# Causal half-block Gram matmuls in the projections phase, with PSUM column tiling, a zeroed accumulator and a three-part Gram store

A Trainium2 kernel in raw Bass, reviewed for correctness before it was run.

## The reference

~~~python
import numpy as np
import jax
import jax.numpy as jnp
def _softmax(x, axis=-1):
    return jax.nn.softmax(x, axis=axis)
def _gelu(x):
    return jax.nn.gelu(x, approximate=True)
def _silu(x):
    return jax.nn.silu(x)
def _sigmoid(x):
    return jax.nn.sigmoid(x)
def _layernorm(x, axis=-1, eps=1e-05):
    m = jnp.mean(x, axis=axis, keepdims=True)
    v = jnp.var(x, axis=axis, keepdims=True)
    return (x - m) / jnp.sqrt(v + eps)
def _scatter_add(tgt, idx, src, axis=0):
    return tgt.at[idx].add(src)
def _segment_sum(src, seg, n):
    return jax.ops.segment_sum(src, seg, n)
kernel_name = 'mk_decoder_postln_d1_seqx_r8_016e7c'
def setup_inputs(seed: int=0):
    np.random.seed(seed)
    _w = jnp.asarray
    def _rec_inputs():
        import jax
        import jax.numpy as jnp
        _rk = jax.random.key(seed)
        x = 0.0003765 + 1 * jax.random.normal(jax.random.fold_in(_rk, 1), (16, 128, 256), jnp.float32)
        _lenS = 128 - jax.random.randint(jax.random.fold_in(_rk, 7), (16,), 0, max(1, 128 // 4) + 1, jnp.int32)
        _lenS2 = 128 - jax.random.randint(jax.random.fold_in(_rk, 8), (16,), 0, max(1, 128 // 4) + 1, jnp.int32)
        _ctx_2048P = jax.random.normal(jax.random.fold_in(_rk, 11), (16, 16, 256), jnp.float32)
        _ctx_2048c = jax.random.dirichlet(jax.random.fold_in(_rk, 511), 0.3 * jnp.ones((16,), jnp.float32), (16, 128))
        _ctx_2048t = jnp.einsum('bsk,bkd->bsd', _ctx_2048c, _ctx_2048P)
        _ctx_2048t = _ctx_2048t * jax.lax.rsqrt(jnp.mean(jnp.square(_ctx_2048t)) + 1e-12) * 0.953939
        ctx_2048 = -0.000292821 + 1.00034 * (_ctx_2048t + 0.3 * jax.random.normal(jax.random.fold_in(_rk, 611), (16, 128, 256), jnp.float32))
        return (x, ctx_2048)
    x, ctx_2048 = _rec_inputs()
    def _L0_attn_setup():
        import jax, jax.numpy as jnp
        import numpy as np
        B, S, HID = (1, 128, 256)
        H, DQK, DV = (16, 128, 128)
        K = 4
        SCALE = DQK ** (-0.5)
        def _dwconv_causal(x_btc, wk, bk, seq):
            y = jax.lax.conv_general_dilated(x_btc.transpose(0, 2, 1), wk, (1,), [(K - 1, K - 1)], dimension_numbers=('NCH', 'OIH', 'NCH'), feature_group_count=wk.shape[0])
            return (y[:, :, :seq] + bk[None, :, None]).transpose(0, 2, 1)
        def _kda_forward(x, Wq, Wk, Wv, Wa, ba, Wb, bb, Wg, Wo, qc_w, qc_b, kc_w, kc_b, vc_w, vc_b, ln_g, ln_b):
            Bb, Ss, _ = x.shape
            q = x @ Wq.T
            k = x @ Wk.T
            v = x @ Wv.T
            q = jax.nn.silu(_dwconv_causal(q, qc_w, qc_b, Ss))
            k = jax.nn.silu(_dwconv_causal(k, kc_w, kc_b, Ss))
            v = jax.nn.silu(_dwconv_causal(v, vc_w, vc_b, Ss))
            q = q.reshape(Bb, Ss, H, DQK)
            k = k.reshape(Bb, Ss, H, DQK) * SCALE
            v = v.reshape(Bb, Ss, H, DV)
            a = jax.nn.sigmoid(x @ Wa.T + ba).reshape(Bb, Ss, H, DV)
            beta = jax.nn.sigmoid(x @ Wb.T + bb)
            def step(St, inp):
                kt, qt, vt, at, bt = inp
                Sk = jnp.einsum('bhij,bhj->bhi', St, kt)
                err = Sk - vt
                Sn = at[..., None] * St - (bt[..., None] * err)[..., None] * kt[:, :, None, :]
                ot = jnp.einsum('bhij,bhj->bhi', Sn, qt)
                return (Sn, ot)
            tfirst = lambda u: u.transpose(1, 0, 2, 3)
            S0 = jnp.zeros((Bb, H, DV, DQK), x.dtype)
            _, outs = jax.lax.scan(step, S0, (tfirst(k), tfirst(q), tfirst(v), tfirst(a), beta.transpose(1, 0, 2)))
            out = outs.transpose(1, 0, 2, 3)
            mu = out.mean(-1, keepdims=True)
            var = out.var(-1, keepdims=True)
            o = (out - mu) * jax.lax.rsqrt(var + 1e-05) * ln_g + ln_b
            g = jax.nn.sigmoid(x @ Wg.T).reshape(Bb, Ss, H, DV)
            o = (o * g).reshape(Bb, Ss, H * DV)
            return o @ Wo.T
        key = jax.random.key(seed)
        ks = jax.random.split(key, 12)
        w = lambda i, shape, sc=0.02: jax.random.normal(ks[i], shape, jnp.float32) * sc
        return dict(x=jax.random.normal(ks[0], (B, S, HID), jnp.float32), Wq=w(1, (H * DQK, HID)), Wk=w(2, (H * DQK, HID)), Wv=w(3, (H * DV, HID)), Wa=w(4, (H * DV, HID)), ba=jnp.zeros((H * DV,), jnp.float32), Wb=w(5, (H, HID)), bb=jnp.zeros((H,), jnp.float32), Wg=w(6, (H * DV, HID)), Wo=w(7, (HID, H * DV)), qc_w=w(8, (H * DQK, 1, K), 0.2), qc_b=jnp.zeros((H * DQK,), jnp.float32), kc_w=w(9, (H * DQK, 1, K), 0.2), kc_b=jnp.zeros((H * DQK,), jnp.float32), vc_w=w(10, (H * DV, 1, K), 0.2), vc_b=jnp.zeros((H * DV,), jnp.float32), ln_g=jnp.ones((DV,), jnp.float32), ln_b=jnp.zeros((DV,), jnp.float32))
    _L0_attn_all = _L0_attn_setup()
    _L0_attn_in = {k: v for k, v in _L0_attn_all.items() if k in ('Wq', 'Wk', 'Wv', 'Wa', 'ba', 'Wb', 'bb', 'Wg', 'Wo', 'qc_w', 'qc_b', 'kc_w', 'kc_b', 'vc_w', 'vc_b', 'ln_g', 'ln_b')}
    del _L0_attn_all
    def _L0_xattn_setup():
        import jax, jax.numpy as jnp
        import numpy as np
        key = jax.random.key(seed)
        k1, k2, k3, k4, k5 = jax.random.split(key, 5)
        B, D_MODEL, L = (2, 128, 256)
        HEAD_DIM = 8
        H = D_MODEL // HEAD_DIM
        return {'k': jax.random.normal(k1, (B, D_MODEL, L), dtype=jnp.float32), 'v': jax.random.normal(k2, (B, D_MODEL, L), dtype=jnp.float32), 'q': jax.random.normal(k3, (B, D_MODEL, L), dtype=jnp.float32), 'ssm_kernel': jax.random.normal(k4, (H, L), dtype=jnp.float32), 'D': jax.random.normal(k5, (H,), dtype=jnp.float32), 'head_dim': HEAD_DIM}
    _L0_xattn_all = _L0_xattn_setup()
    _L0_xattn_in = {k: v for k, v in _L0_xattn_all.items() if k in ('ssm_kernel', 'D')}
    del _L0_xattn_all
    def _L0_ffn_setup():
        import jax, jax.numpy as jnp
        import numpy as np
        TOP_K = 6
        N_GROUP = 8
        TOPK_GROUP = 3
        CAPACITY = 96
        RSF = 1.0
        key = jax.random.key(seed)
        ks = jax.random.split(key, 8)
        B, S, H = (1, 512, 256)
        E, M = (64, 176)
        MS = 352
        sc = 0.02
        return {'hidden_states': jax.random.normal(ks[0], (B, S, H), jnp.float32), 'gate_weight': jax.random.normal(ks[1], (E, H), jnp.float32) * sc, 'Wg': jax.random.normal(ks[2], (E, M, H), jnp.float32) * sc, 'Wu': jax.random.normal(ks[3], (E, M, H), jnp.float32) * sc, 'Wd': jax.random.normal(ks[4], (E, H, M), jnp.float32) * sc, 'Sg': jax.random.normal(ks[5], (MS, H), jnp.float32) * sc, 'Su': jax.random.normal(ks[6], (MS, H), jnp.float32) * sc, 'Sd': jax.random.normal(ks[7], (H, MS), jnp.float32) * sc}
    _L0_ffn_all = _L0_ffn_setup()
    _L0_ffn_in = {k: v for k, v in _L0_ffn_all.items() if k in ('gate_weight', 'Wg', 'Wu', 'Wd', 'Sg', 'Su', 'Sd')}
    del _L0_ffn_all
    return {'x': x, 'ctx_2048': ctx_2048, 'L0_attn_Wq': _L0_attn_in['Wq'], 'L0_attn_Wk': _L0_attn_in['Wk'], 'L0_attn_Wv': _L0_attn_in['Wv'], 'L0_attn_Wa': _L0_attn_in['Wa'], 'L0_attn_ba': _L0_attn_in['ba'], 'L0_attn_Wb': _L0_attn_in['Wb'], 'L0_attn_bb': _L0_attn_in['bb'], 'L0_attn_Wg': _L0_attn_in['Wg'], 'L0_attn_Wo': _L0_attn_in['Wo'], 'L0_attn_qc_w': _L0_attn_in['qc_w'], 'L0_attn_qc_b': _L0_attn_in['qc_b'], 'L0_attn_kc_w': _L0_attn_in['kc_w'], 'L0_attn_kc_b': _L0_attn_in['kc_b'], 'L0_attn_vc_w': _L0_attn_in['vc_w'], 'L0_attn_vc_b': _L0_attn_in['vc_b'], 'L0_attn_ln_g': _L0_attn_in['ln_g'], 'L0_attn_ln_b': _L0_attn_in['ln_b'], 'L0_xattn_ssm_kernel': _L0_xattn_in['ssm_kernel'], 'L0_xattn_D': _L0_xattn_in['D'], 'L0_ffn_gate_weight': _L0_ffn_in['gate_weight'], 'L0_ffn_Wg': _L0_ffn_in['Wg'], 'L0_ffn_Wu': _L0_ffn_in['Wu'], 'L0_ffn_Wd': _L0_ffn_in['Wd'], 'L0_ffn_Sg': _L0_ffn_in['Sg'], 'L0_ffn_Su': _L0_ffn_in['Su'], 'L0_ffn_Sd': _L0_ffn_in['Sd']}
def reference(x, ctx_2048, L0_attn_Wq, L0_attn_Wk, L0_attn_Wv, L0_attn_Wa, L0_attn_ba, L0_attn_Wb, L0_attn_bb, L0_attn_Wg, L0_attn_Wo, L0_attn_qc_w, L0_attn_qc_b, L0_attn_kc_w, L0_attn_kc_b, L0_attn_vc_w, L0_attn_vc_b, L0_attn_ln_g, L0_attn_ln_b, L0_xattn_ssm_kernel, L0_xattn_D, L0_ffn_gate_weight, L0_ffn_Wg, L0_ffn_Wu, L0_ffn_Wd, L0_ffn_Sg, L0_ffn_Su, L0_ffn_Sd):
    import jax
    import jax.numpy as jnp
    def _L0_attn_ref(x, Wq, Wk, Wv, Wa, ba, Wb, bb, Wg, Wo, qc_w, qc_b, kc_w, kc_b, vc_w, vc_b, ln_g, ln_b):
        import jax, jax.numpy as jnp
        import numpy as np
        B, S, HID = (1, 128, 256)
        H, DQK, DV = (16, 128, 128)
        K = 4
        SCALE = DQK ** (-0.5)
        def _dwconv_causal(x_btc, wk, bk, seq):
            y = jax.lax.conv_general_dilated(x_btc.transpose(0, 2, 1), wk, (1,), [(K - 1, K - 1)], dimension_numbers=('NCH', 'OIH', 'NCH'), feature_group_count=wk.shape[0])
            return (y[:, :, :seq] + bk[None, :, None]).transpose(0, 2, 1)
        def _kda_forward(x, Wq, Wk, Wv, Wa, ba, Wb, bb, Wg, Wo, qc_w, qc_b, kc_w, kc_b, vc_w, vc_b, ln_g, ln_b):
            Bb, Ss, _ = x.shape
            q = x @ Wq.T
            k = x @ Wk.T
            v = x @ Wv.T
            q = jax.nn.silu(_dwconv_causal(q, qc_w, qc_b, Ss))
            k = jax.nn.silu(_dwconv_causal(k, kc_w, kc_b, Ss))
            v = jax.nn.silu(_dwconv_causal(v, vc_w, vc_b, Ss))
            q = q.reshape(Bb, Ss, H, DQK)
            k = k.reshape(Bb, Ss, H, DQK) * SCALE
            v = v.reshape(Bb, Ss, H, DV)
            a = jax.nn.sigmoid(x @ Wa.T + ba).reshape(Bb, Ss, H, DV)
            beta = jax.nn.sigmoid(x @ Wb.T + bb)
            def step(St, inp):
                kt, qt, vt, at, bt = inp
                Sk = jnp.einsum('bhij,bhj->bhi', St, kt)
                err = Sk - vt
                Sn = at[..., None] * St - (bt[..., None] * err)[..., None] * kt[:, :, None, :]
                ot = jnp.einsum('bhij,bhj->bhi', Sn, qt)
                return (Sn, ot)
            tfirst = lambda u: u.transpose(1, 0, 2, 3)
            S0 = jnp.zeros((Bb, H, DV, DQK), x.dtype)
            _, outs = jax.lax.scan(step, S0, (tfirst(k), tfirst(q), tfirst(v), tfirst(a), beta.transpose(1, 0, 2)))
            out = outs.transpose(1, 0, 2, 3)
            mu = out.mean(-1, keepdims=True)
            var = out.var(-1, keepdims=True)
            o = (out - mu) * jax.lax.rsqrt(var + 1e-05) * ln_g + ln_b
            g = jax.nn.sigmoid(x @ Wg.T).reshape(Bb, Ss, H, DV)
            o = (o * g).reshape(Bb, Ss, H * DV)
            return o @ Wo.T
        return _kda_forward(x, Wq, Wk, Wv, Wa, ba, Wb, bb, Wg, Wo, qc_w, qc_b, kc_w, kc_b, vc_w, vc_b, ln_g, ln_b)
    def _L0_xattn_ref(k, v, q, ssm_kernel, D, head_dim):
        import jax, jax.numpy as jnp
        import numpy as np
        B, HD, L = k.shape
        H = HD // head_dim
        fft_size = 2 * L
        k_ = k.reshape(B, H, head_dim, L)
        v_ = v.reshape(B, H, head_dim, L)
        q_ = q.reshape(B, H, head_dim, L)
        kv = jnp.einsum('bhil,bhjl->bijhl', k_, v_)
        kv_f = jnp.fft.rfft(kv, n=fft_size)
        kernel_f = jnp.fft.rfft(ssm_kernel, n=fft_size)
        y = jnp.fft.irfft(kv_f * kernel_f, n=fft_size)[..., :L]
        out = y + kv * D[None, None, None, :, None]
        out = jnp.einsum('bijhl,bhil->bjhl', out, q_)
        out = jnp.transpose(out, (0, 2, 1, 3)).reshape(B, H * head_dim, L)
        return out.astype(k.dtype)
    def _L0_ffn_ref(hidden_states, gate_weight, Wg, Wu, Wd, Sg, Su, Sd):
        import jax, jax.numpy as jnp
        import numpy as np
        TOP_K = 6
        N_GROUP = 8
        TOPK_GROUP = 3
        CAPACITY = 96
        RSF = 1.0
        B, S, H = hidden_states.shape
        E, M, _ = Wg.shape
        K, NG, TG, C = (TOP_K, N_GROUP, TOPK_GROUP, CAPACITY)
        x = hidden_states.reshape(-1, H)
        T = x.shape[0]
        logits = x.astype(jnp.float32) @ gate_weight.astype(jnp.float32).T
        scores = jax.nn.softmax(logits, axis=-1)
        group_scores = scores.reshape(T, NG, E // NG).max(axis=-1)
        _, gidx = jax.lax.top_k(group_scores, TG)
        gmask = jnp.zeros((T, NG), scores.dtype).at[jnp.arange(T)[:, None], gidx].set(1.0)
        smask = jnp.repeat(gmask, E // NG, axis=1)
        tmp_scores = jnp.where(smask > 0, scores, 0.0)
        topk_w, topk_i = jax.lax.top_k(tmp_scores, K)
        topk_w = topk_w * RSF
        flat = topk_i.reshape(-1)
        oh = jax.nn.one_hot(flat, E, dtype=jnp.int32)
        pos = jnp.sum(jnp.cumsum(oh, axis=0) * oh, axis=-1) - 1
        slot = flat * C + jnp.minimum(pos, C - 1)
        tok = jnp.arange(T * K) // K
        buf = jnp.zeros((E * C, H), x.dtype).at[slot].set(x[tok]).reshape(E, C, H)
        g = jnp.einsum('ech,emh->ecm', buf, Wg)
        u = jnp.einsum('ech,emh->ecm', buf, Wu)
        out = jnp.einsum('ecm,ehm->ech', jax.nn.silu(g) * u, Wd).reshape(E * C, H)
        yk = out[slot].reshape(T, K, H)
        y = jnp.sum(yk * topk_w[..., None].astype(yk.dtype), axis=1)
        shared = jax.nn.silu(x @ Sg.T) * (x @ Su.T) @ Sd.T
        return (y + shared).reshape(B, S, H)
    x = _layernorm(x + _L0_attn_ref(x, L0_attn_Wq, L0_attn_Wk, L0_attn_Wv, L0_attn_Wa, L0_attn_ba, L0_attn_Wb, L0_attn_bb, L0_attn_Wg, L0_attn_Wo, L0_attn_qc_w, L0_attn_qc_b, L0_attn_kc_w, L0_attn_kc_b, L0_attn_vc_w, L0_attn_vc_b, L0_attn_ln_g, L0_attn_ln_b), axis=-1)
    x = _layernorm(x + _L0_xattn_ref(ctx_2048, ctx_2048, x, L0_xattn_ssm_kernel, L0_xattn_D, 8), axis=-1)
    x = _layernorm(x + _L0_ffn_ref(x, L0_ffn_gate_weight, L0_ffn_Wg, L0_ffn_Wu, L0_ffn_Wd, L0_ffn_Sg, L0_ffn_Su, L0_ffn_Sd), axis=-1)
    return x
_drawn_inputs = setup_inputs
def setup_inputs(seed=0):
    import zlib
    import numpy as np
    out = dict(_drawn_inputs(seed))
    spreads = {'L0_attn_ba': (0.0, 0.8),
     'L0_attn_bb': (0.0, 0.8),
     'L0_attn_qc_b': (0.0, 0.1),
     'L0_attn_kc_b': (0.0, 0.1),
     'L0_attn_vc_b': (0.0, 0.1),
     'L0_attn_ln_g': (1.0, 0.6),
     'L0_attn_ln_b': (0.0, 0.1)}
    factors = {'L0_attn_Wa': 8.0,
     'L0_attn_Wb': 6.697,
     'L0_attn_Wg': 4.806,
     'L0_ffn_gate_weight': 8.0,
     'L0_ffn_Wg': 8.0,
     'L0_ffn_Wu': 8.0,
     'L0_ffn_Wd': 8.0,
     'L0_ffn_Sg': 2.891,
     'L0_ffn_Su': 2.846,
     'L0_ffn_Sd': 2.855}
    for name, (base, spread) in spreads.items():
        noise = np.random.default_rng([zlib.crc32(name.encode()), seed]).standard_normal(out[name].shape)
        drawn = base * np.exp(spread * noise) if base else spread * noise
        out[name] = jnp.asarray(drawn.astype(out[name].dtype))
    for name, factor in factors.items():
        out[name] = (out[name] * factor).astype(out[name].dtype)
    return out
~~~

## The kernel before

This version passed the check below.

Parts that the change does not touch are left out, as marked.

~~~python
from contextlib import ExitStack
import concourse.bass as bass
import numpy as np
from concourse import mybir
FP32 = mybir.dt.float32
BF16 = mybir.dt.bfloat16
INT32 = mybir.dt.int32
UINT32 = mybir.dt.uint32
ALU = mybir.AluOpType
ACT = mybir.ActivationFunctionType
AXIS_X = mybir.AxisListType.X
P = 128
B, T, D = 16, 128, 256
H, DH = 16, 128
KT = D // P
TOK = B * T
TAPS = 4
EPS = 1e-5
DMA = 16
PAD = 8
C = 16
NCHUNK = T // C
HK, HD2 = 16, 8
E, M, TOPK, GROUPS, TOPG, CAP = 64, 176, 6, 8, 3, 96
MS = 352
MS_PARTS = [(0, 128), (128, 128), (256, 96)]
ROW = D + E
SUMS = 3
class Pool:
    def __init__(self, nc, ctx):
        self.nc, self.ctx, self.sems = nc, ctx, []
    def sb(self, name, shape, dt=FP32):
        return self.ctx.enter_context(self.nc.sbuf_tensor(name, shape, dt))
    def ps(self, name, shape):
        return self.ctx.enter_context(self.nc.psum_tensor(name, shape, FP32))
    def sem(self, name, num=None):
        self.sems.append(self.ctx.enter_context(self.nc.semaphore(name, num)))
        return self.sems[-1]
def clear(nc, sems):
    numbers = sorted(s.num for s in sems)
    assert numbers == list(range(numbers[0], numbers[-1] + 1))
    with nc.Block() as block:
        @block.sync
        def _(sp):
            sp.sem_clear(range(numbers[0], numbers[-1] + 1))
def projections(nc, xT, w_heads, waT, ba, wbT, bb_col, bb_row, a_dram, bv_dram, gram_dram, beta_dram):
    QB = 4
    NQ = B // QB
    KINDS = 3
    UNITS = NQ * KINDS
    K_SCALE, Q_SCALE = 1.0 / DH, float(DH) ** -0.5
    SET = 4
    SETS = H // SET
    with ExitStack() as ctx:
        m = Pool(nc, ctx)
        x_sb = m.sb("p1_x", [P, KT, TOK])
        head_sb = [m.sb(f"p1_w{i}", [P, KT * KINDS * P + KINDS * (TAPS + 1)]) for i in range(2)]
        w_sb = [t[:, 0:KT * KINDS * P].rearrange("p (k s c) -> p k s c", k=KT, s=KINDS) for t in head_sb]
        par = [t[:, KT * KINDS * P:].rearrange("p (s x) -> p s x", s=KINDS) for t in head_sb]
        wa_sb = m.sb("p1_wa", [P, KT, H * P])
        ba_sb, ba_part, ba_sel = (m.sb(f"p1_ba{n}", [3, H * P]) for n in ("", "_part", "_sel"))
        ba_low, ba_parts = (m.sb(f"p1_ba_{n}", [3, H * P], BF16) for n in ("low", "parts"))
        ones3 = m.sb("p1_ones3", [3, P], BF16)
        wb_sb = m.sb("p1_wb", [P, KT, H])
        bbc_sb = m.sb("p1_bbc", [H, 1])
        bbr_sb = m.sb("p1_bbr", [1, H])
        ones = m.sb("p1_ones", [1, P])
        ident = m.sb("p1_ident", [P, P])
        beta_t = m.sb("p1_beta_t", [P, B, H])
        beta_h = m.sb("p1_beta_h", [H, TOK])
        y = [m.sb(f"p1_y{i}", [P, QB * T]) for i in range(4)]
        sig = [m.sb(f"p1_sig{i}", [P, QB * T]) for i in range(2)]
        kq = [m.sb(f"p1_kq{i}", [P, QB, 2, T]) for i in range(2)]
        v = [m.sb(f"p1_v{i}", [P, QB, T]) for i in range(2)]
        gram = [m.sb(f"p1_gram{i}", [P, QB, NCHUNK, 2, C]) for i in range(2)]
        bv = [m.sb(f"p1_bv{i}", [P, QB, P]) for i in range(2)]
        dec = [m.sb(f"p1_dec{i}", [P, SET, P]) for i in range(2)]
        ps_proj = [m.ps(f"p1_ps_proj{i}", [P, QB * T]) for i in range(4)]
        ps_gram = m.ps("p1_ps_gram", [P, QB, 2 * T])
        ps_v = m.ps("p1_ps_v", [P, QB, P])
        ps_a = m.ps("p1_ps_a", [P, SET, P])
        w_loaded = [m.sem(f"p1_w_loaded{i}") for i in range(2)]
        consts = m.sem("p1_consts")
        wa_loaded = m.sem("p1_wa_loaded")
        made = m.sem("p1_made")
        split = m.sem("p1_split")
        SPLIT = 10
        beta_mm = m.sem("p1_beta_mm")
        beta_sig = m.sem("p1_beta_sig")
        beta_out = m.sem("p1_beta_out")
        proj_done = m.sem("p1_proj_done")
        y_init = m.sem("p1_y_init")
        tap = m.sem("p1_tap")
        conv_done = m.sem("p1_conv_done")
        sig_done = m.sem("p1_sig_done")
        silu_done = m.sem("p1_silu_done")
        gram_done = m.sem("p1_gram_done")
        a_done = m.sem("p1_a_done")
        gram_k_cp, gram_q_cp = m.sem("p1_gram_k_cp"), m.sem("p1_gram_q_cp")
        bv_cp = m.sem("p1_bv_cp")
        a_cp = m.sem("p1_a_cp")
        gram_out, bv_out, a_out = ([m.sem(f"p1_{n}_out{i}") for i in range(2)] for n in ("gram", "bv", "a"))
        block = ctx.enter_context(nc.Block())
        def last_head(hs, j):
            return isinstance(hs, int) and (hs, j) == (SETS - 1, SET - 1)
# ... lines 106 to 110 left out
        def _(sp):
            sp.dma_start(x_sb[:], xT.rearrange("(k p) t -> p k t", p=P)).then_inc(consts, DMA)
            sp.dma_start(wb_sb[:], wbT.rearrange("(k p) h -> p k h", p=P)).then_inc(consts, DMA)
            sp.dma_start(bbc_sb[:], bb_col).then_inc(consts, DMA)
            sp.dma_start(bbr_sb[:], bb_row).then_inc(consts, DMA)
            sp.dma_start(ba_sb[:], ba.broadcast_to([3, H * P])).then_inc(consts, DMA)
            sp.dma_start(wa_sb[:], waT.rearrange("(k p) c -> p k c", p=P)).then_inc(wa_loaded, DMA)
            sp.wait_ge(beta_sig, 2)
            sp.dma_start(beta_dram.rearrange("b h t -> h b t"),
                         beta_h[:].rearrange("h (b t) -> h b t", b=B)).then_inc(beta_out, DMA)
            with sp.Fori(0, SETS) as hs:
                for j in range(SET):
                    h = hs * SET + j
                    for n in range(NQ):
                        i = n % 2
                        at = hs * (SET * NQ) + j * NQ + n + 1
                        b0 = n * QB
                        sp.wait_ge(a_cp, at)
                        sp.dma_start(a_dram[j * NQ + n, bass.ds(hs * SET, SET), :, :].rearrange("h t i -> t h i"),
                                     dec[i][:]).then_inc(a_out[i], DMA)
                        sp.wait_ge(bv_cp, at)
                        sp.dma_start(bv_dram[b0:b0 + QB, bass.ds(h, 1), :, :].rearrange("b h t i -> t (b h) i"),
                                     bv[i][:]).then_inc(bv_out[i], DMA)
                        sp.wait_ge(gram_k_cp, at)
                        sp.wait_ge(gram_q_cp, at)
                        sp.dma_start(gram_dram[b0:b0 + QB, :, :, bass.ds(h, 1), :].rearrange("b c t h e -> t (b c) (h e)"),
                                     gram[i][:].rearrange("p b c s e -> p (b c) (s e)")).then_inc(gram_out[i], DMA)
            sp.wait_ge(beta_out, DMA)
            for i in range(2):
                sp.wait_ge(a_out[i], DMA * H * NQ // 2)
            for i in range(2):
                sp.wait_ge(bv_out[i], DMA * H * NQ // 2)
            for i in range(2):
                sp.wait_ge(gram_out[i], DMA * H * NQ // 2)
        @block.gpsimd
        def _(pool):
            nc.gpsimd.memset(ones[:], 1.0).then_inc(made, 1)
            nc.gpsimd.memset(ones3[:], 1.0).then_inc(made, 1)
            nc.gpsimd.memset(ident[:], 0.0).then_inc(made, 1)
            pool.wait_ge(made, 3)
            nc.gpsimd.affine_select(out=ident[:], in_=ident[:], compare_op=ALU.not_equal, fill=1.0, base=0,
                                    pattern=[[-1, P]], channel_multiplier=1).then_inc(made, 1)
            for j in range(2):
                pool.dma_start(head_sb[j][:], w_heads[j]).then_inc(w_loaded[j], DMA)
            with pool.Fori(0, SETS) as hs:
                for j in range(SET):
                    for u in range(UNITS):
                        n, kind = divmod(u, KINDS)
                        at = hs * (SET * UNITS) + j * UNITS + u + 1
                        pool.wait_ge(sig_done, at)
                        if j or n >= 2:
                            pool.wait_ge(gram_done, hs * (SET * NQ) + j * NQ + n - 1)
                        dst = v[n % 2][:].rearrange("p b t -> p b t") if kind == 2 else kq[n % 2][:, :, kind, :]
                        nc.gpsimd.tensor_tensor(out=dst, in0=y[u % 4][:].rearrange("p (b t) -> p b t", b=QB),
                                                in1=sig[u % 2][:].rearrange("p (b t) -> p b t", b=QB),
                                                op=ALU.mult).then_inc(silu_done, 1)
                    pool.wait_ge(proj_done, hs * (SET * UNITS) + (j + 1) * UNITS)
                    pool.wait_ge(conv_done, hs * (SET * UNITS) + (j + 1) * UNITS)
                    pool.dma_start(head_sb[j % 2][:], w_heads[bass.ds((hs * SET + (j + 2)) % H, 1)]
                                   .rearrange("a p x -> p (a x)")).then_inc(w_loaded[j % 2], DMA)
            for j in range(2):
                pool.wait_ge(w_loaded[j], DMA * (H // 2 + 1))
        @block.tensor
        def _(pe):
            pe.wait_ge(consts, DMA * 5)
            pe.wait_ge(made, 4)
            for q in range(NQ):
                for k in range(KT):
                    nc.tensor.matmul(ps_proj[q][0:H, :], wb_sb[:, k, :], x_sb[:, k, q * 512:(q + 1) * 512],
                                     start=(k == 0), stop=(k == KT - 1))
            for b in range(B):
                for k in range(KT):
                    nc.tensor.matmul(ps_gram[:, 0, b * H:(b + 1) * H],
                                     x_sb[:, k, b * T:(b + 1) * T], wb_sb[:, k, :], start=(k == 0), stop=False)
                last = nc.tensor.matmul(ps_gram[:, 0, b * H:(b + 1) * H], ones[:], bbr_sb[:], start=False, stop=True)
            last.then_inc(beta_mm, 1)
            pe.wait_ge(beta_sig, 2)
            pe.wait_ge(split, SPLIT)
            def project(hs, j, n):
                for kind in range(KINDS):
                    u = n * KINDS + kind
                    if not first_units(hs, j, u):
                        pe.wait_ge(conv_done, hs * (SET * UNITS) + j * UNITS + u - 3)
                    for k in range(KT):
                        last = nc.tensor.matmul(ps_proj[u % 4][:], w_sb[j % 2][:, k, kind, :],
                                                x_sb[:, k, n * 512:(n + 1) * 512], start=(k == 0), stop=(k == KT - 1))
                    last.then_inc(proj_done, 1)
            def decays(hs, j, n):
                pe.wait_ge(a_cp, hs * (SET * NQ) + j * NQ + n)
                t0 = (j * NQ + n) * T
                heads = bass.ds(hs * (SET * P), SET * P)
                for k in range(KT):
                    nc.tensor.matmul(ps_a[:].rearrange("p h i -> p (h i)"), x_sb[:, k, t0:t0 + T], wa_sb[:, k, heads],
                                     start=(k == 0), stop=False)
                nc.tensor.matmul(ps_a[:].rearrange("p h i -> p (h i)"), ones3[:], ba_parts[:, heads],
                                 start=False, stop=True).then_inc(a_done, 1)
            def grams(hs, j, n):
                at = hs * (SET * NQ) + j * NQ + n
                pe.wait_ge(silu_done, hs * (SET * UNITS) + j * UNITS + (n + 1) * KINDS)
                pe.wait_ge(gram_k_cp, at)
                pe.wait_ge(gram_q_cp, at)
                pe.wait_ge(bv_cp, at)
                for b in range(QB):
                    nc.tensor.matmul(ps_gram[:, b, :], kq[n % 2][:, b, 0, :],
                                     kq[n % 2][:, b, :, :].rearrange("p s t -> p (s t)"), start=True, stop=True)
                for b in range(QB):
                    last = nc.tensor.transpose(ps_v[:, b, :], v[n % 2][:, b, :], ident[:])
                last.then_inc(gram_done, 1)
            def head(hs, j):
                for n in range(NQ):
                    if n + 1 < NQ:
                        project(hs, j, n + 1)
                    elif not last_head(hs, j):
                        nhs, nj = next_head(hs, j)
                        pe.wait_ge(w_loaded[nj % 2], nhs * (SET // 2 * DMA) + (nj // 2 + 1) * DMA)
                        project(nhs, nj, 0)
                    decays(hs, j, n)
                    grams(hs, j, n)
            pe.wait_ge(w_loaded[0], DMA)
            project(0, 0, 0)
            pe.wait_ge(wa_loaded, DMA)
            with pe.Fori(0, SETS - 1) as hs:
                for j in range(SET):
# ... lines 234 to 237 left out
        def _(act):
            act.wait_ge(beta_mm, 1)
            for q in range(NQ):
                last = nc.scalar.activation(beta_h[:, q * 512:(q + 1) * 512], ps_proj[q][0:H, :], ACT.Sigmoid,
                                            bias=bbc_sb[:, 0:1])
            last.then_inc(beta_sig, 1)
            nc.scalar.activation(beta_t[:].rearrange("p b h -> p (b h)"), ps_gram[:, 0, :], ACT.Sigmoid).then_inc(beta_sig, 1)
            def first_tap(hs, j, u):
                h = hs * 2 + j
# ... lines 247 to 250 left out
                    act.wait_ge(silu_done, at - 3)
                nc.scalar.activation(y[u % 4][:], ps_proj[u % 4][:], ACT.Identity,
                                     bias=par[j % 2][:, kind, TAPS:TAPS + 1],
                                     scale=par[j % 2][:, kind, TAPS - 1:TAPS]).then_inc(y_init, 1)
            def sigmoid(hs, j, u):
                at = hs * (SET * UNITS) + j * UNITS + u
                act.wait_ge(conv_done, at + 1)
                if j or u >= 2:
                    act.wait_ge(silu_done, at - 1)
                else:
                    act.wait_ge(silu_done, hs * (SET * UNITS))
                nc.scalar.activation(sig[u % 2][:], y[u % 4][:], ACT.Sigmoid).then_inc(sig_done, 1)
            def copies(hs, j, n):
                at = hs * (SET * NQ) + j * NQ + n
                i = n % 2
                act.wait_ge(a_out[i], hs * (SET * NQ // 2 * DMA) + (j * NQ + n) // 2 * DMA)
                act.wait_ge(a_done, at + 1)
                nc.scalar.activation(dec[i][:], ps_a[:], ACT.Sigmoid).then_inc(a_cp, 1)
                act.wait_ge(gram_out[i], hs * (SET * NQ // 2 * DMA) + (j * NQ + n) // 2 * DMA)
                act.wait_ge(gram_done, at + 1)
                for half, scale, done in ((0, K_SCALE, gram_k_cp), (1, Q_SCALE, gram_q_cp)):
                    nc.scalar.activation(gram[i][:, :, :, half, :],
                                         ps_gram[:, :, half * T:(half + 1) * T].rearrange("p b (c s) -> p b c s", c=NCHUNK),
                                         ACT.Copy, scale=scale).then_inc(done, 1)
            def head(hs, j):
                for n in range(NQ):
                    for kind in range(KINDS):
                        sigmoid(hs, j, n * KINDS + kind)
                        if n + 1 < NQ:
                            first_tap(hs, j, (n + 1) * KINDS + kind)
                        elif not last_head(hs, j):
                            first_tap(*next_head(hs, j), kind)
                    copies(hs, j, n)
            for kind in range(KINDS):
                first_tap(0, 0, kind)
            with act.Fori(0, SETS - 1) as hs:
                for j in range(SET):
                    head(hs, j)
            for j in range(SET):
                head(SETS - 1, j)
        @block.vector
        def _(dve):
            dve.wait_ge(consts, DMA * 5)
            dve.wait_ge(made, 4)
            at = 0
            def then(ins):
                nonlocal at
                at += 1
                ins.then_inc(split, 1)
                dve.wait_ge(split, at)
            for part in range(3):
                if part < 2:
                    then(nc.vector.tensor_copy(ba_low[:], ba_sb[:]))
                    then(nc.vector.tensor_copy(ba_part[:], ba_low[:]))
                    piece = ba_part
                else:
                    piece = ba_sb
                mine = ident[0:3, part:part + 1]
                if part == 0:
                    then(nc.vector.tensor_scalar(ba_sel[:], piece[:], mine, None, ALU.mult))
                else:
                    then(nc.vector.scalar_tensor_tensor(out=ba_sel[:], in0=piece[:], scalar=mine, in1=ba_sel[:],
                                                        op0=ALU.mult, op1=ALU.add))
                if part < 2:
                    then(nc.vector.tensor_tensor(out=ba_sb[:], in0=ba_sb[:], in1=ba_part[:], op=ALU.subtract))
            then(nc.vector.tensor_copy(ba_parts[:], ba_sel[:]))
            assert at == SPLIT, at
            dve.wait_ge(beta_sig, 2)
            def conv(hs, j, u):
                kind = u % KINDS
                at = hs * (SET * UNITS) + j * UNITS + u
                dve.wait_ge(y_init, at + 1)
                yv = y[u % 4][:].rearrange("p (b t) -> p b t", b=QB)
                pv = ps_proj[u % 4][:].rearrange("p (b t) -> p b t", b=QB)
                for s in range(1, TAPS):
                    if s > 1:
# ... lines 327 to 332 left out
            def head(hs, j):
                for n in range(NQ):
                    for kind in range(KINDS):
                        if n + 1 < NQ:
                            conv(hs, j, (n + 1) * KINDS + kind)
                        elif not last_head(hs, j):
                            conv(*next_head(hs, j), kind)
                    at = hs * (SET * NQ) + j * NQ + n
                    dve.wait_ge(gram_done, at + 1)
                    dve.wait_ge(bv_out[n % 2], hs * (SET * NQ // 2 * DMA) + (j * NQ + n) // 2 * DMA)
                    for b in range(QB):
                        last = nc.vector.tensor_scalar(
                            bv[n % 2][:, b, :], ps_v[:, b, :],
                            beta_t[:, n * QB + b, bass.ds(hs * SET + j, 1)], None, ALU.mult)
                    last.then_inc(bv_cp, 1)
            for kind in range(KINDS):
# ... lines 349 to 360 left out
def recurrence(nc, late, last_out, xT, wgT, woT, a_dram, bv_dram, gram_dram, beta_dram, hist_dram, sums_dram, o_dram):
    GR = 2
    BG = B // GR
    HU = H // 2
    UB = H // HU
    UNITS = BG * UB
    NTURN = 3
    QUADS = HU // 4
    HALF = C // 2
    OLD = T - 2 * C
    ROUNDS = NCHUNK - 1
    PIECE = 2 * C
    LEAVES = GR * NCHUNK
    NZ = 2
    NS = 2
    ZB = BG // 2
    PAIRS = HALF * (HALF + 1) // 2
    DO = 4
    NDO = 2
    NW = 2
    BANKS = 4
    CHAINS = 4
    CLEARED = 5 + 2 * NTURN
    UNITS_AFTER = (0, 0, 1, 2, 2, 2, 3, 3)
    UNITS_NEAR = UNITS - sum(UNITS_AFTER)
    with ExitStack() as ctx:
# ... lines 387 to 394 left out
        pp = m.sb("p2_pp", [P, HALF, DH])
        turned = [m.sb(f"p2_turned{i}", [C + OLD, HU, DH]) for i in range(NTURN)]
        gcol = [m.sb(f"p2_gcol{i}", [C + OLD, HU, 2 * C]) for i in range(NTURN)]
        sums = [m.sb(f"p2_sums{i}", [P, UB * QUADS, DH]) for i in range(NS)]
# ... lines 399 to 406 left out
        NN = 2
# ... lines 408 to 432 left out
        hist_done = [m.sem(f"p2_hist_done{g}") for g in range(GR)]
        kept = [m.sem(f"p2_kept{g}") for g in range(GR)]
        turned_in = [m.sem(f"p2_turned_in{i}") for i in range(NTURN)]
        mm_done = m.sem("p2_mm_done")
# ... lines 437 to 446 left out
        MIDDLE = 2 + 1 + HALF + 1 + 2
        HALF_STEPS = [sum(step_ops(half, k) + scale_ops(half, k) for k in range(HALF)) for half in range(2)]
        STEPS = sum(HALF_STEPS) + MIDDLE + 1
# ... lines 450 to 466 left out
        def loads(n):
            return sum(3 if x % UNITS < NTURN else 2 for x in range(n % NTURN, n + 1, NTURN))
        def seq_rows(dram, g, t0, n):
            return dram[g * BG:(g + 1) * BG, :, bass.ds(t0, n), :].rearrange("b h t i -> (b h) t i")
        @block.vector
        def _(dve):
            for g in range(GR):
                nc.vector.memset(zo[g][:], 0.0).then_inc(zo_zero, 1)
            def leaf(c, g):
# ... lines 476 to 489 left out
                def add_scaled(acc, row, scalar):
                    return done(nc.vector.scalar_tensor_tensor(out=acc, in0=row, scalar=scalar, in1=acc,
                                                               op0=ALU.mult, op1=ALU.add))
                def gram(half, r, s):
                    return gd[g][:, half * HALF + r, s:s + 1]
                dve.wait_ge(lo_in, c * (GR * DMA) + (g + 1) * DMA)
# ... lines 496 to 500 left out
                def step(half, k, p_at, w_at, u_at):
# ... lines 502 to 522 left out
                    for r in range(k):
                        if k >= CHAINS and r % 2:
                            after(side_at)
                            if r == 1:
                                side_at = done(nc.vector.tensor_scalar(side, old[:, r, :], gram(half, r, s), None, ALU.mult))
                            else:
                                side_at = add_scaled(side, old[:, r, :], gram(half, r, s))
                        else:
                            after(z_at)
                            z_at = add_scaled(z, old[:, r, :], gram(half, r, s))
                    if k >= CHAINS:
                        after(max(z_at, side_at))
                        z_at = add(z, z, side)
                    after(max(z_at, w_at))
                    u_at = done(nc.vector.scalar_tensor_tensor(
                        out=new[:, k, :], in0=z, scalar=beta[g][:, s:s + 1], in1=w[g][:, 1 + s, :],
                        op0=ALU.mult, op1=ALU.subtract, reverse1=True))
                    assert base + u_at == rows_at(at, s), (u_at, rows_at(at, s) - base)
                    return p_at, w_at, u_at
                p_at = w_at = u_at = o_at = 0
                for k in range(HALF):
                    p_at, w_at, u_at = step(0, k, p_at, w_at, u_at)
                    if k % 4 == 3:
                        after(p_at)
                        if k == HALF - 1:
                            after(u_at)
                            dve.sem_inc(half_done, 1)
                        rows = slice(k - 3, k + 1)
                        o_at = mul(zo[g][:, 1, rows, :], zo[g][:, 1, rows, :], pp[:, rows, :])
                        assert base + o_at == scaled_at(at, k // 4)
                after(o_at)
# ... lines 554 to 564 left out
                if 0 < c < ROUNDS:
                    after(d_at)
                    dve.wait_ge(kept[g], c * 2)
                    for r0, rows in pieces(c):
                        nc.vector.tensor_tensor(out=hist[g][:, r0:r0 + rows], in0=hist[g][:, r0:r0 + rows],
                                                in1=zo[g][:, 0, 0:1, :].broadcast_to([P, rows, DH]),
                                                op=ALU.mult).then_inc(hist_done[g], 1)
# ... lines 572 to 602 left out
        def _(pool):
# ... lines 604 to 630 left out
            def load_sums(at):
                c, g = divmod(at, GR)
                pool.wait_ge(o_out[g], (c + 1) * DMA)
                if c + 1 < ROUNDS:
                    pool.wait_ge(kept[g], (c + 1) * 2)
                for half in range(2):
                    seqs = slice(half * ZB * H, (half + 1) * ZB * H)
# ... lines 638 to 640 left out
            def store_u(at):
                c, g = divmod(at, GR)
                for half, rows in ((0, zo[g][:, 0, 1:1 + HALF, :]), (1, w[g][:, 1 + HALF:, :])):
                    r0 = c * C + half * HALF
                    pool.dma_start(hist_dram[g, r0:r0 + HALF].rearrange("r p i -> p r i"), rows).then_inc(u_saved[g], DMA)
            load_half(0, 0)
            load_gram(0, 0)
# ... lines 648 to 660 left out
            for i in range(NTURN):
                nc.gpsimd.memset(turned[i][:], 0.0).then_inc(cleared, 1)
                nc.gpsimd.memset(gcol[i][:], 0.0).then_inc(cleared, 1)
            pool.wait_ge(cleared, CLEARED)
            for at in range(LEAVES):
# ... lines 666 to 678 left out
                if c < ROUNDS:
                    pool.wait_ge(u_saved[g], (c + 1) * 2 * DMA)
                    if c + 1 < ROUNDS:
                        pool.wait_ge(kept[g], (c + 1) * 2)
                    pool.wait_ge(pair_mm, (at + 1) * 2 * PAIRS)
                    for i in range(2):
# ... lines 685 to 688 left out
        def _(sp):
# ... lines 690 to 692 left out
            for at in range(ROUNDS * GR):
# ... lines 694 to 696 left out
                def load_columns(u):
                    n = at * UNITS + u
                    b, h0 = u // UB, u % UB * HU
                    if n >= NTURN:
                        sp.wait_ge(mm_done, n - NTURN + 1)
                    sp.dma_start(gcol[n % NTURN][0:rows], gram_dram[g * BG + b, c + 1, 0:rows, h0:h0 + HU]).then_inc(
                        turned_in[n % NTURN], DMA)
                def load_rows(u, r0, r1):
                    n = at * UNITS + u
                    sp.dma_start(turned[n % NTURN][r0:r1], hist_dram[g, r0:r1, u * HU:(u + 1) * HU]).then_inc(
                        turned_in[n % NTURN], DMA)
                for j, (r0, n) in enumerate(pieces(c)):
# ... lines 709 to 731 left out
        def _(pe):
# ... lines 733 to 765 left out
            def own_rows(at, s):
# ... lines 767 to 778 left out
                if s % 4 == 3:
                    pe.wait_ge(step_done, scaled_at(at, s // 4))
                    nc.tensor.matmul(ps_o[s // 4 % 2][:].rearrange("p s i -> p (s i)"), ident[:],
                                     zo[g][:, 1, s - 3:s + 1, :].rearrange("p s i -> p (s i)"),
                                     start=False, stop=True).then_inc(o_bank, 1)
            for at in range(LEAVES):
                units = UNITS if 0 < at <= ROUNDS * GR else 0
# ... lines 786 to 802 left out
        def _(act):
# ... lines 804 to 847 left out
            def keep(at):
                c, g = divmod(at, GR)
                act.wait_ge(leaf_done, at + 1)
                nc.scalar.copy(hist[g][:, c * C:c * C + HALF, :], zo[g][:, 0, 1:1 + HALF, :]).then_inc(kept[g], 1)
                nc.scalar.copy(hist[g][:, c * C + HALF:(c + 1) * C, :], w[g][:, 1 + HALF:, :]).then_inc(kept[g], 1)
            made = 0
            near_blocks(0)
# ... lines 855 to 905 left out
MOMENT_STEPS = 7
def attention_out(nc, late, last_out, x, o_dram, ln_g, ln_b, x1_dram, x1T_dram):
    PB = 2
    PAIRS = B // PB
    HEADS4 = H // 4
    with ExitStack() as ctx:
# ... lines 912 to 951 left out
        NORM_STEPS = PB * (H + MOMENT_STEPS + H - 1)
        STEPS = NORM_STEPS + PB * 2 + MOMENT_STEPS
        @block.sync
        def _(sp):
            for b in range(PB):
                sp.dma_start(o[b][:], o_dram[b, :, :, 0:DH].rearrange("h t i -> t h i")).then_inc(o_in[b], DMA)
            sp.dma_start(lg[:], ln_g).then_inc(consts, DMA)
            sp.dma_start(lb[:], ln_b).then_inc(consts, DMA)
            for b in range(PB):
                sp.dma_start(xr[b][:], x[b]).then_inc(x_in[b], DMA)
            sp.wait_ge(last_out, DMA * NCHUNK)
            with sp.Fori(1, PAIRS) as p:
                row = sp.snap(p * PB)
                for b in range(PB):
                    sp.wait_ge(normed, (p - 1) * PB + b + 1)
                    sp.dma_start(o[b][:], o_dram[bass.ds(row + b, 1), :, :, 0:DH].rearrange("a h t i -> t (a h) i")).then_inc(o_in[b], DMA)
                for b in range(PB):
                    sp.wait_ge(x1_ready, p * PB)
                    sp.dma_start(xr[b][:], x[bass.ds(row + b, 1)].rearrange("a t n -> (a t) n")).then_inc(x_in[b], DMA)
            for b in range(PB):
                sp.wait_ge(x1_out[b], DMA * PAIRS)
# ... lines 973 to 1005 left out
        def _(pe):
# ... lines 1007 to 1017 left out
            def heads(p):
                for b in range(PB):
                    pe.wait_ge(normed, p * PB + b + 1)
                    for q in range(HEADS4):
                        n = b * HEADS4 + q
                        pe.wait_ge(affine, p * (PB * HEADS4) + max(n - 1, 0))
                        for e in range(4):
                            last = nc.tensor.transpose(ps_t[n % 2][:, e, :], on[b][:, 4 * q + e, :], ident[:])
                        last.then_inc(turned, 1)
            def project(p):
                for b in range(PB):
# ... lines 1029 to 1053 left out
        def _(act):
# ... lines 1055 to 1061 left out
            def affine_heads(p):
                for b in range(PB):
                    if b == 0 and not (isinstance(p, int) and p == 0):
                        act.wait_ge(out_mm, p * PB)
                    for q in range(HEADS4):
                        n = b * HEADS4 + q
                        act.wait_ge(turned, p * (PB * HEADS4) + n + 1)
                        nc.scalar.activation(y[b][:, 4 * q:4 * q + 4, :], ps_t[n % 2][:], ACT.Identity,
                                             bias=lb[:, 0:1], scale=lg[:, 0:1]).then_inc(affine, 1)
            def store(p):
                row = p * PB if isinstance(p, int) else act.snap(p * PB)
                for b in range(PB):
                    act.wait_ge(x1_ready, p * PB + b + 1)
                    act.dma_start(x1_dram[bass.ds(row + b, 1)].rearrange("a t n -> (a t) n"), x1[b][:]).then_inc(x1_out[b], DMA)
                    if not (isinstance(p, int) and p == 0):
                        act.wait_ge(x1t_out[b], p * DMA)
# ... lines 1078 to 1082 left out
            gates(0, 0)
            act.wait_ge(consts, 2 * DMA)
            affine_heads(0)
            gates(1, 1)
# ... lines 1087 to 1096 left out
        def _(dve):
            def normalize(p, st):
# ... lines 1099 to 1105 left out
                for b in range(PB):
                    dve.wait_ge(head_rstd, p * PB + b + 1)
                    if not isinstance(p, int):
                        dve.wait_ge(turned, p * (PB * HEADS4))
                    for h in range(H):
                        ins = nc.vector.tensor_scalar(on[b][:, h, :], o[b][:, h, :], hm[b][:, h:h + 1], hr[b][:, h:h + 1],
# ... lines 1112 to 1136 left out
            st = Steps(dve, steps, NORM_STEPS)
            dve.wait_ge(turned, PB * HEADS4)
            normalize(1, st)
            residual(0, st)
# ... lines 1141 to 1158 left out
def long_conv(nc, carry, ctxR, kpad, dcol, x1_dram, x1T_dram, kz_dram, gwT, sguT, sdT, rows_dram, sums_dram):
    HPAIR = HK // 2
    PAIRC = HD2 * HD2
    with ExitStack() as ctx:
# ... lines 1163 to 1186 left out
        def _(sp):
# ... lines 1188 to 1192 left out
            sp.dma_start(kz_dram, kz[:]).then_inc(kz_out, DMA)
            sp.dma_start(rows[:], x1_dram.rearrange("b t n -> t b n")).then_inc(rows_in, DMA)
            sp.wait_ge(kz_out, DMA)
            with sp.Fori(0, HPAIR) as hp:
# ... lines 1197 to 1279 left out
def experts(nc, carry, spent, spent_later, wguT, wdT, rows_dram, sums_dram, out):
    free = iter(spent + spent_later)
    NT = TOK // P
    SM = len(MS_PARTS)
    MAIN, TAIL = M - P // 2, P // 2
    WROW = KT * 2 * M + D
    NPRE, NW, XPRE, NX, NY = 4, 16, 12, 12, 6
    CHUNKS = E * CAP // P
    LO, HI, LANE = 8, CAP // 8, P // 8
    EIGHTS = 1.5 * 2.0 ** 26
    with ExitStack() as outer:
# ... lines 1291 to 1306 left out
        with ExitStack() as ctx:
# ... lines 1308 to 1318 left out
            SENT, TAKEN, GS = -2.0, -1.0, 2 * GROUPS - TOPG
# ... lines 1320 to 1332 left out
            HT = NT // 2
# ... lines 1334 to 1362 left out
            MADE = 7
# ... lines 1364 to 1368 left out
            LATE = 3
# ... lines 1370 to 1413 left out
            def _(pe):
# ... lines 1415 to 1489 left out
                for half in halves:
                    nc.tensor.matmul(ps_r[:, half, :], ones[:], pre[:, :, half].rearrange("p e t -> p t e"), start=False, stop=True)
                nc.tensor.matmul(ps_c, ones[:], pre[:, :, NT - 1], start=True, stop=True).then_inc(ranked, 1)
                pe.wait_ge(cnt_read, 1)
                down(0)
# ... lines 1495 to 1684 left out
        with ExitStack() as ctx:
# ... lines 1686 to 1707 left out
            GAIN, UP = slice(0, 2 * CAP), slice(2 * CAP, 3 * CAP)
# ... lines 1709 to 1745 left out
            def _(pe):
# ... lines 1747 to 1771 left out
                def down(e):
# ... lines 1773 to 1776 left out
                    nc.tensor.matmul(y, hh[e % 3][:], w[e % NW][0:MAIN, KT * 2 * M:WROW], start=True, stop=False)
                    nc.tensor.matmul(y, ht[e % 3][:], wt[e % NW][:], start=False, stop=True).then_inc(down_mm, 1)
                for e in range(3):
                    turn(e)
# ... lines 1781 to 1824 left out
            def _(dve):
                def copy_x(e):
# ... lines 1827 to 1833 left out
                    nc.vector.tensor_copy(xt[q % 2][:, :, j, :], turned[:, :, 0:CAP])
                    nc.vector.tensor_copy(xt[q % 2][:, :, 3, 32 * j:32 * (j + 1)], turned[:, :, CAP:P]).then_inc(xt_cp, 1)
                def gate(e):
                    dve.wait_ge(sig_done, e + 1)
# ... lines 1838 to 1854 left out
        with ExitStack() as ctx:
            m = Pool(nc, ctx)
            NG = 4
# ... lines 1858 to 1900 left out
            def _(pe):
                for i in range(NT):
                    nc.tensor.matmul(ps_o[:, i, :], over_t[:, i * P:(i + 1) * P], last_e[:], start=True, stop=True).then_inc(over_mm, 1)
            @block.scalar
            def _(act):
# ... lines 1906 to 1942 left out
INPUTS = ("x", "xT", "w_heads", "waT", "ba", "wbT", "bb_col", "bb_row", "wgT", "woT", "ln_g", "ln_b", "ctxR", "kpad", "dcol",
          "gwT", "sguT", "sdT", "wguT", "wdT")
def decoder_layer(nc, i, out):
    def scratch(name, *shape):
        return nc.dram_tensor(name, list(shape), FP32).ap()
# ... lines 1948 to 1995 left out
def kernel(**inputs):
# ... lines 1997 to 2000 left out
    handles = {n: nc.dram_tensor(f"in_{n}", laid[n].shape, mybir.dt.from_np(laid[n].dtype), kind="ExternalInput").ap()
               for n in INPUTS}
    out = nc.dram_tensor("out_0", (B, T, D), FP32, kind="ExternalOutput").ap()
# ... lines 2004 to 2007 left out
~~~

## The change

The recurrence only needs Gram entries whose column time is not earlier than their row time, so the block of late rows against early columns is no longer computed. Each batch's Gram becomes two 64-row matmuls. Batches in the second half of a group have their row halves swapped, so that neighbouring matmuls fall on different column halves of the PE array and on different PSUM banks and can overlap. The skipped block is given a finite value by zeroing `ps_gram` once, and the store to `gram_dram` is split into three DMAs that undo the swap.

~~~diff
--- before.py
+++ after.py
@@ -50,8 +50,10 @@
     UNITS = NQ * KINDS
     K_SCALE, Q_SCALE = 1.0 / DH, float(DH) ** -0.5
     SET = 4
     SETS = H // SET
+    TH = T // 2
+    GRAM = 3 * DMA
     with ExitStack() as ctx:
         m = Pool(nc, ctx)
         x_sb = m.sb("p1_x", [P, KT, TOK])
         head_sb = [m.sb(f"p1_w{i}", [P, KT * KINDS * P + KINDS * (TAPS + 1)]) for i in range(2)]
@@ -83,9 +85,9 @@
         consts = m.sem("p1_consts")
         wa_loaded = m.sem("p1_wa_loaded")
         made = m.sem("p1_made")
         split = m.sem("p1_split")
-        SPLIT = 10
+        SPLIT = 11
         beta_mm = m.sem("p1_beta_mm")
         beta_sig = m.sem("p1_beta_sig")
         beta_out = m.sem("p1_beta_out")
         proj_done = m.sem("p1_proj_done")
@@ -132,17 +134,20 @@
                         sp.dma_start(bv_dram[b0:b0 + QB, bass.ds(h, 1), :, :].rearrange("b h t i -> t (b h) i"),
                                      bv[i][:]).then_inc(bv_out[i], DMA)
                         sp.wait_ge(gram_k_cp, at)
                         sp.wait_ge(gram_q_cp, at)
-                        sp.dma_start(gram_dram[b0:b0 + QB, :, :, bass.ds(h, 1), :].rearrange("b c t h e -> t (b c) (h e)"),
-                                     gram[i][:].rearrange("p b c s e -> p (b c) (s e)")).then_inc(gram_out[i], DMA)
+                        kept = gram[i][:].rearrange("p b c s e -> p b c (s e)")
+                        for b1, p0, t0, rows in ((0, 0, 0, T), (QB // 2, 0, TH, TH), (QB // 2, TH, 0, TH)):
+                            sp.dma_start(gram_dram[b0 + b1:b0 + b1 + QB // 2, :, t0:t0 + rows, bass.ds(h, 1), :]
+                                         .rearrange("b c t h e -> t (b c) (h e)"),
+                                         kept[p0:p0 + rows, b1:b1 + QB // 2].rearrange("p b c e -> p (b c) e")).then_inc(gram_out[i], DMA)
             sp.wait_ge(beta_out, DMA)
             for i in range(2):
                 sp.wait_ge(a_out[i], DMA * H * NQ // 2)
             for i in range(2):
                 sp.wait_ge(bv_out[i], DMA * H * NQ // 2)
             for i in range(2):
-                sp.wait_ge(gram_out[i], DMA * H * NQ // 2)
+                sp.wait_ge(gram_out[i], GRAM * H * NQ // 2)
         @block.gpsimd
         def _(pool):
             nc.gpsimd.memset(ones[:], 1.0).then_inc(made, 1)
             nc.gpsimd.memset(ones3[:], 1.0).then_inc(made, 1)
@@ -173,8 +178,9 @@
         @block.tensor
         def _(pe):
             pe.wait_ge(consts, DMA * 5)
             pe.wait_ge(made, 4)
+            pe.wait_ge(split, 1)
             for q in range(NQ):
                 for k in range(KT):
                     nc.tensor.matmul(ps_proj[q][0:H, :], wb_sb[:, k, :], x_sb[:, k, q * 512:(q + 1) * 512],
                                      start=(k == 0), stop=(k == KT - 1))
@@ -209,11 +215,14 @@
                 pe.wait_ge(silu_done, hs * (SET * UNITS) + j * UNITS + (n + 1) * KINDS)
                 pe.wait_ge(gram_k_cp, at)
                 pe.wait_ge(gram_q_cp, at)
                 pe.wait_ge(bv_cp, at)
-                for b in range(QB):
-                    nc.tensor.matmul(ps_gram[:, b, :], kq[n % 2][:, b, 0, :],
-                                     kq[n % 2][:, b, :, :].rearrange("p s t -> p (s t)"), start=True, stop=True)
+                for b in range(QB // 2):
+                    for later, turned in ((0, 0), (0, 1), (1, 1), (1, 0)):
+                        rows, t0 = slice((later ^ turned) * TH, ((later ^ turned) + 1) * TH), later * TH
+                        batch = b + turned * QB // 2
+                        nc.tensor.matmul(ps_gram[rows, batch, :].rearrange("p (s t) -> p s t", s=2)[:, :, t0:],
+                                         kq[n % 2][:, batch, 0, t0:t0 + TH], kq[n % 2][:, batch, :, t0:], start=True, stop=True)
                 for b in range(QB):
                     last = nc.tensor.transpose(ps_v[:, b, :], v[n % 2][:, b, :], ident[:])
                 last.then_inc(gram_done, 1)
             def head(hs, j):
@@ -265,9 +274,9 @@
                 i = n % 2
                 act.wait_ge(a_out[i], hs * (SET * NQ // 2 * DMA) + (j * NQ + n) // 2 * DMA)
                 act.wait_ge(a_done, at + 1)
                 nc.scalar.activation(dec[i][:], ps_a[:], ACT.Sigmoid).then_inc(a_cp, 1)
-                act.wait_ge(gram_out[i], hs * (SET * NQ // 2 * DMA) + (j * NQ + n) // 2 * DMA)
+                act.wait_ge(gram_out[i], hs * (SET * NQ // 2 * GRAM) + (j * NQ + n) // 2 * GRAM)
                 act.wait_ge(gram_done, at + 1)
                 for half, scale, done in ((0, K_SCALE, gram_k_cp), (1, Q_SCALE, gram_q_cp)):
                     nc.scalar.activation(gram[i][:, :, :, half, :],
                                          ps_gram[:, :, half * T:(half + 1) * T].rearrange("p b (c s) -> p b c s", c=NCHUNK),
@@ -289,16 +298,17 @@
             for j in range(SET):
                 head(SETS - 1, j)
         @block.vector
         def _(dve):
-            dve.wait_ge(consts, DMA * 5)
-            dve.wait_ge(made, 4)
             at = 0
             def then(ins):
                 nonlocal at
                 at += 1
                 ins.then_inc(split, 1)
                 dve.wait_ge(split, at)
+            then(nc.vector.memset(ps_gram[:], 0.0))
+            dve.wait_ge(consts, DMA * 5)
+            dve.wait_ge(made, 4)
             for part in range(3):
                 if part < 2:
                     then(nc.vector.tensor_copy(ba_low[:], ba_sb[:]))
                     then(nc.vector.tensor_copy(ba_part[:], ba_low[:]))
~~~

## The check

The check is the build for the chip, then a run in the instruction-level simulator with its race detector on. The run must end, and the outputs must be finite and agree with the reference within bounds. The ways it can end:

A. it passes
B. a data race: two accesses to the same memory (SBUF, PSUM or DRAM) that nothing orders, a PSUM bank conflict among them
C. a semaphore race: a wait that different increments can meet, or an increment or clear that is not ordered with a wait and can change what the wait sees
D. deadlock or hang: instructions wait on each other for ever, whether the build finds the cycle, the simulator stops, or the run times out
E. NaN or inf turns up in an output or on the way
F. wrong values: finite, but they differ from the reference by more than the check allows
G. a read of memory that was never written or still holds another tile's data, or an access out of bounds
H. the build refuses the kernel: no space, an operand or instruction that the hardware rules do not allow, or a check of the builder such as low-precision accumulation
I. the chip stops the program with an error

## The review, before the run

**Index map of the new matmuls.** `rows` starts at `(later ^ turned) * TH` and `batch = b + turned * QB // 2`.
- Batches 0 and 1: early rows go to partitions 0–63, late rows to 64–127.
- Batches 2 and 3: late rows go to 0–63, early rows to 64–127.
- The store triples `(0, 0, 0, T)`, `(QB // 2, 0, TH, TH)`, `(QB // 2, TH, 0, TH)` undo exactly this. Partitions 0–63 of batches 2–3 go to t 64–127, and partitions 64–127 go to t 0–63.
- The three destinations are disjoint and cover every (b, c, t) of the group.
- Shapes agree: out is [64, 2, 128−t0], moving operand [128, 2, 128−t0], stationary [128, 64]. N is 256 or 128.

**PSUM.** `ps_gram` is 4 KiB per partition: batches 0–1 in one bank, 2–3 in the next. With four `ps_proj` banks, `ps_v` and `ps_a`, all eight banks are used, as before.
- Every Gram matmul has `start=True, stop=True`, so none accumulates. A start clears bits, not data, as the Trainium skill's PSUM page says, so finished neighbours and the zeroed block survive. The old code already read batch 0 after batch 1's start in the same bank.
- An output at partition 64 with 64 columns is a legal column tile. The stationary operand starts at partition 0, so no row tiling is involved.

**The block no longer written.** Late rows against t' < 64 are still read by the two `ACT.Copy` activations and stored.
- Batches 1–3 hold zeros from the memset.
- Batch 0 holds beta logits, because the beta matmuls fill `ps_gram[:, 0, :]` on all 128 partitions. These are stale but finite.
- The visible consumers are causal. `load_columns` reads chunk `c + 1`, rows `0:rows`; `gcol` has 112 rows, which is seven chunks and matches the largest earlier history. The `gram(half, r, s)` reads use earlier rows inside one 16-step chunk, which never straddles t = 64.
- The exact value of `rows` and the body of `load_gram` are not shown. The old entries there were real products, so any use of the non-causal key–query ones with non-zero weight would already have failed.

**Memset ordering.** DVE zeroes `ps_gram` and increments `split`. PE waits `split >= 1` before the beta matmuls. ACT reads only after `beta_mm` or `gram_done`, both downstream of PE. DVE does not depend on PE at this point, so there is no cycle.

**Count of `split`.** 1 memset + 4 + 4 + 1 + 1 = 11, equal to `SPLIT = 11`. The builder's assert holds and PE's later wait is reachable.

**Count of `gram_out`.** Three DMAs of 16 give 48 per use, with 32 uses per buffer.
- The final wait is 48·16·4//2 = 1536.
- ACT waits `hs*384 + (j*NQ+n)//2*48`, the full total of all earlier uses of that buffer. No DMA of the next use can be in flight then, because SP issues only after `gram_k_cp` and `gram_q_cp`. A partial set of the three cannot meet the wait.

**Buffer reuse.** PE still waits `gram_k_cp`, `gram_q_cp` and `bv_cp` before rewriting PSUM. `kq` is still released by `gram_done` on the last transpose, and PE completes matmuls in order.

**Access patterns.** `(b c)` still merges on the DRAM side because all chunks are kept; the t slice is its own dimension. In SBUF, `kept[p0:p0+rows, b1:b1+QB//2]` takes its partitions from dim 0 only.

**Least trust.** The column-tiled fp32 matmul at PSUM partition 64 deserves it, since acceptance depends on the builder deriving the tile position. Next is the exactness of overlap detection for the two DMAs that interleave in t over the same batches.

Chances: A 0.82, B 0.04, C 0.01, D 0.01, E 0.02, F 0.03, G 0.02, H 0.04, I 0.01.

Forecast: A.

## The result

The version passed the check. It also gave the right result on a Trainium2 chip.

## Which parts matter

Each of these was run through the same check:

- the change without its part at lines 87 to 137 (from `SPLIT = 10`) of the kernel before: was refused by the build ("AssertionError: 11 /   line 2011, in kernel: decoder_layer(nc, handles, out) /   line 1962, in decoder_layer: projections(nc, i["xT"], i["w_heads"], i["waT"], i["ba"], i["wbT"], i["bb_col"], i["bb_row"], a, bv, gram, beta)")
- the change without its part at lines 177 to 215 (from `for q in range(NQ):`) of the kernel before: failed with a data race ("PsumBankConflict: PSUM bank conflict (core 0): PE WRITE(p1_ps_gram) and the earlier DVE WRITE(p1_ps_gram) both use PSUM bank 4, partitions 0-31, and nothing orders them: the earlier instruction is DVE instruction #1 and engine PE is only synchronized with DVE instructions through #0. Two engines may not access one 2048-byte PSUM bank within the same 32-partition quadrant at the same time, reads included and whether or not their bytes overlap (here partitions 0-127 on DVE and 0-127 on PE): the bank is one single-ported RAM per partition and the hardware d")
- the change without its part at lines 293 to 301 (from `dve.wait_ge(consts, DMA * 5)`) of the kernel before: was refused by the build ("AssertionError: 10 /   line 2013, in kernel: decoder_layer(nc, handles, out) /   line 1964, in decoder_layer: projections(nc, i["xT"], i["w_heads"], i["waT"], i["ba"], i["wbT"], i["bb_col"], i["bb_row"], a, bv, gram, beta)")

## Why

**Zeroing against the beta matmuls.** The riskiest new order is DVE's `then(nc.vector.memset(ps_gram[:], 0.0))` against PE. PE's first writes to `ps_gram` are the beta matmuls into `ps_gram[:, 0, b * H:(b + 1) * H]`, and they wait for nothing else from DVE. The added `pe.wait_ge(split, 1)` closes this.

A run decides it. Without the PE part, the checker reported a bank conflict between "PE WRITE(p1_ps_gram)" and "the earlier DVE WRITE(p1_ps_gram)" in bank 4, with PE synchronized "with DVE instructions through #0". That part also held the new Gram matmuls. The later Gram writes, however, stand behind `pe.wait_ge(split, SPLIT)`, so the unordered write is a beta matmul.

The threshold 1 works because the memset is the first `then`; it also stands above the `consts` and `made` waits. Placed after another `then`, the wait would be met by the wrong instruction (not run). Since the memset waits for nothing, DVE and PE cannot block each other here.

**The count of `split`.** One memset and ten bias steps make 11. `assert at == SPLIT, at` ties the two together. With the constant part left out the build stopped with "AssertionError: 11", and with the memset part left out it stopped with "AssertionError: 10". In both cases the assert fired first, so those runs say nothing about what else the parts held.

**The block no longer computed.** ACT still copies all of `ps_gram`, and SP stores it. In batches 1 to 3 of a group, late rows against early columns get only the memset's zeros. In batch 0 they keep beta logits, because the beta matmuls cover all 256 columns of `ps_gram[:, 0, :]`. Both are finite.

Without the zeroing, batches 1 to 3 would be read unwritten; that is read from the code, not run. The visible consumers use, as far as the printed lines show, earlier rows against later columns: `gram_dram[g * BG + b, c + 1, 0:rows, h0:h0 + HU]` and `gram(half, r, s)`. The value of `rows` and the body of `load_gram` are not printed; the correct output agrees with this.

**The swapped halves.** `(later ^ turned)` puts the early rows of batches 2 and 3 on partitions 64–127. The triples `(QB // 2, 0, TH, TH)` and `(QB // 2, TH, 0, TH)` send each half back to its own time rows. Leaving the second and third DMA unswapped would exchange the halves in DRAM and give wrong values (not run).

**Partial writes of a bank.** Each Gram matmul has `start=True, stop=True` and accumulates nothing. On the Trainium skill's PSUM page, a start clears flags and leaves data alone. The zeros and the finished neighbours therefore survive.

**The store's semaphore.** Three DMAs of 16 make `GRAM` = 48 per use. Each buffer is used 32 times, so SP's last wait is 1536. ACT waits for 48 times the number of earlier uses, and no DMA of the next use can start before ACT's copies. Had ACT kept the old multiples of 16, its wait could be met with two of the three DMAs still reading `gram[i]` (not run).

**Not settled.** No run isolates the store, the index map or the `GRAM` waits. They rest on the arithmetic above and on the pass. Nothing shown gives the speed.

## On a chip

The version gave the right result on a Trainium2 chip, so the 64-column tiles at PSUM partition 64 work there. A simulator pass alone would leave open two column tiles running at once in one bank; the Trainium skill's PSUM page says different column tiles may do so on disjoint partitions. Whether they do overlap and save time rests on nothing shown.

## The review in hindsight

The forecast was right. The deciding steps were the memset order ("PE waits `split >= 1` before the beta matmuls"), the count of 11, and the finding that the skipped block is finite and unused. The runs with parts left out confirm the first two directly. The review also saw that batch 0 keeps beta logits instead of zeros and closed that by following the visible consumers and, for the lines not printed, by arguing that any weighted use of the old non-causal key–query products would already have failed.

There is one real flaw, in the intent: it says neighbouring matmuls fall "on different PSUM banks". The order `((0, 0), (0, 1), (1, 1), (1, 0))` gives partition halves low, high, low, high, but banks first, second, second, first. The second and third matmuls, and the fourth and the next group's first, share a bank on different halves. The review did not examine that sharing; it turned out harmless.

## What to carry to other kernels

When a kernel zeroes a PSUM tensor once so that skipped blocks stay finite, look for the earliest access to that bank by another engine, including set-up work that borrows the tensor, and order it after the zeroing. A wait on a low count of a shared semaphore names an instruction only by its place, so check that the intended one increments first. When one DMA becomes several on one semaphore, scale every wait on it, both the buffer's reuse wait and the final one, and check that no DMA of a later use can add to the count while the DMAs that such a wait counts may still be in flight.
